# A change to a kernel

A Trainium2 kernel in raw Bass. Each change is traced through the code before it is run; then its result is given, and at the end why.

## The inputs

The reference program's inputs, by name, type and shape:

~~~text
dense_ctx: float32 [512, 16]
ids: int32 [512, 27]
tbl_0: float32 [1250, 128]
tbl_1: float32 [1000, 128]
tbl_2: float32 [12500, 128]
tbl_3: float32 [1250, 128]
tbl_4: float32 [125000, 128]
tbl_5: float32 [1000, 128]
tbl_6: float32 [12500, 128]
tbl_7: float32 [1000, 128]
tbl_8: float32 [1000, 128]
tbl_9: float32 [1250, 128]
tbl_10: float32 [1000, 128]
tbl_11: float32 [12500, 128]
tbl_12: float32 [12500, 128]
tbl_13: float32 [12500, 128]
tbl_14: float32 [12500, 128]
tbl_15: float32 [1250, 128]
tbl_16: float32 [1000, 128]
tbl_17: float32 [1000, 128]
tbl_18: float32 [1250, 128]
tbl_19: float32 [12500, 128]
tbl_20: float32 [12500, 128]
tbl_21: float32 [1250, 128]
tbl_22: float32 [1250, 128]
tbl_23: float32 [1250, 128]
tbl_24: float32 [1250, 128]
tbl_25: float32 [1000, 128]
tbl_26: float32 [1250, 128]
W_top1: float32 [367, 512]
b_top1: float32 [512]
W_top2: float32 [512, 256]
b_top2: float32 [256]
W_top3: float32 [256, 1]
~~~

## The kernel

This version passes the check below.

~~~python
from contextlib import ExitStack
import concourse.bass as bass
import concourse.mybir as mybir
import numpy as np
FP32 = mybir.dt.float32
FP32R = mybir.dt.float32r
INT32 = mybir.dt.int32
ALU = mybir.AluOpType
ACT = mybir.ActivationFunctionType
P = 128
BATCH = 512
DIM = 128
ROWS = [1250, 1000, 12500, 1250, 125000, 1000, 12500, 1000, 1000, 1250, 1000, 12500, 12500, 12500,
        12500, 1250, 1000, 1000, 1250, 12500, 12500, 1250, 1250, 1250, 1250, 1000, 1250]
NF = len(ROWS)
DENSE = 16
H1, H2 = 512, 256
TILES = BATCH // P
CHUNK = 125
SELECTED = sorted(sorted(range(NF), key=lambda f: (ROWS[f], f))[:8], key=lambda f: (ROWS[f], f))
LOOKED_UP = [f for f in range(NF) if f not in SELECTED]
SLOTS = LOOKED_UP + SELECTED
NS, NL = len(SELECTED), len(LOOKED_UP)
CHUNKS = [ROWS[f] // CHUNK for f in SELECTED]
MAX_CHUNKS = max(CHUNKS)
FIRST_CHUNK = [sum(CHUNKS[:k]) for k in range(NS + 1)]
FIRST_ONEHOT = [FIRST_CHUNK[k] - k for k in range(NS + 1)]
CHUNK_OF = [FIRST_CHUNK[k] + c for k in range(NS) for c in range(CHUNKS[k] - 1)]
SIZES = sorted(set(CHUNKS))
PER_BANK = 4
LOOKUP_GROUPS = [list(range(g, min(g + PER_BANK, NL))) for g in range(0, NL, PER_BANK)]
NG = len(LOOKUP_GROUPS)
QUAD = 32
SIDE = P // QUAD
GROUPS = P // SIDE
STEP_GROUPS = 8
STEPS = GROUPS // STEP_GROUPS
WIDTH = 4
def pack_plan():
    copies, pairs = [], []
    blocks = range(1, NF, WIDTH)
    for b0 in blocks:
        rows = min(WIDTH, NF - b0)
        copies.append((b0 * QUAD, QUAD, rows, b0))
        pairs += [(a, b) for b in range(b0, b0 + rows) for a in range(b0)]
    for r in range(1, WIDTH):
        inner = [b0 for b0 in blocks if b0 + r < NF]
        copies.append(((1 + r) * QUAD + 1, WIDTH * (QUAD + 1), len(inner), r))
        pairs += [(b0 + x, b0 + r) for b0 in inner for x in range(r)]
    return copies, pairs
COPIES, PAIRS = pack_plan()
NPAIRS = NF * (NF - 1) // 2
FEATURES = NPAIRS + DENSE
K1 = -(-FEATURES // P)
K2, K3 = H1 // P, H2 // P
WRITTEN = [sum(count * width for _, _, count, width in COPIES[:n]) for n in range(len(COPIES) + 1)]
COPIES_OF = [min(n for n, w in enumerate(WRITTEN) if w >= min((k + 1) * P, NPAIRS)) for k in range(K1)]
ROOM = max(first + step * count for first, step, count, _ in COPIES)
WARM_UP = 10
LATE = 0
ONEHOT_RING = 10
TABLE_RING = 2
IDS_RING = 3
FEED_RING = 2
def feature_rows():
    at = []
    for a, b in PAIRS:
        i, j = sorted((SLOTS[a], SLOTS[b]))
        at.append(j * (j - 1) // 2 + i)
    return at + list(range(NPAIRS, FEATURES))
def schedule():
    lookups = [("transpose", t, g) for t in range(TILES) for g in range(NG)]
    order = []
    def add(*steps):
        for step in steps:
            if step[0] == "gram" and step[2] == 0:
                while lookups and lookups[0][1] <= step[1]:
                    order.append(lookups.pop(0))
            order.append(step)
    def add_lookups():
        order.append(lookups.pop(0))
    for k in range(NS):
        add(("select", k))
        if k >= LATE:
            add_lookups()
    for t in range(TILES):
        for c in range(STEPS):
            add(("gram", t, c))
            if lookups and lookups[0][1] <= t + 1:
                add_lookups()
            if t == TILES - 1:
                add(*[[("features", t - 1)], [("layer1", t - 1)], [], [("layer2", t - 1), ("layer3", t - 1)]][c])
            elif t:
                add(("features layer1 layer2 layer3".split()[c], t - 1))
    add(*[(stage, TILES - 1) for stage in ("features", "layer1", "layer2", "layer3")])
    return order
SCHEDULE = schedule()
FEED = {step: n for n, step in enumerate(s for s in SCHEDULE if s[0] in ("select", "transpose"))}
def tower(nc, dense, ids, ids_rows, tables, w1, b1, w2, b2, w3, out):
    with ExitStack() as ctx:
        def sb(name, shape, dt=FP32):
            return ctx.enter_context(nc.sbuf_tensor(name, shape, dt))
        def ps(name, shape):
            return ctx.enter_context(nc.psum_tensor(name, shape, FP32))
        def sem(name):
            return ctx.enter_context(nc.semaphore(name))
        ids_sb = sb("ids_sb", [P, TILES, NF], INT32)
        rows_sb = sb("rows_sb", [P, TILES, NL, DIM])
        ids_all = sb("ids_all", [CHUNK, IDS_RING, BATCH], INT32)
        raw = sb("raw", [CHUNK, TABLE_RING, MAX_CHUNKS * DIM])
        hi = sb("hi", [CHUNK, TABLE_RING, MAX_CHUNKS * DIM], FP32R)
        lo = sb("lo", [CHUNK, TABLE_RING, MAX_CHUNKS * DIM], FP32R)
        onehot = sb("onehot", [CHUNK, ONEHOT_RING, BATCH], FP32R)
        onehot_last = sb("onehot_last", [CHUNK, 2, BATCH], FP32R)
        distance = sb("distance", [CHUNK, BATCH])
        number_i = sb("number_i", [CHUNK, 2, MAX_CHUNKS], INT32)
        number = sb("number", [CHUNK, 2, MAX_CHUNKS])
        minus_last = sb("minus_last", [CHUNK, 2])
        embT = sb("embT", [P, TILES, GROUPS, SIDE, QUAD])
        identity = sb("identity", [P, P])
        blocks = sb("blocks", [P, GROUPS, NF])
        square = sb("square", [P, ROOM])
        feats = sb("feats", [P, 2, K1 * P])
        featsT = sb("featsT", [P, K1 * P])
        h1T = sb("h1T", [P, K2 * P])
        h2T = sb("h2T", [P, K3 * P])
        y_sb = sb("y_sb", [1, BATCH])
        w1_sb = sb("w1_sb", [P, K1, H1])
        w2_sb = sb("w2_sb", [P, K2, H2])
        w3_sb = sb("w3_sb", [P, K3])
        b1_sb = sb("b1_sb", [P, K2])
        b2_sb = sb("b2_sb", [P, K3])
        feed = ps("feed", [P, FEED_RING, BATCH])
        gram = ps("gram", [P, 2, 2, BATCH])
        mlp = ps("mlp", [P, 2, BATCH])
        ids_in = sem("ids_in")
        gathered = [[sem(f"gathered_{t}_{g}") for g in range(NG)] for t in range(TILES)]
        table_in = [sem(f"table_in_{r}") for r in range(TABLE_RING)]
        ids_all_in = [sem(f"ids_all_in_{r}") for r in range(IDS_RING)]
        w_in = sem("w_in")
        dense_in = [sem(f"dense_in_{t}") for t in range(2)]
        out_done = sem("out_done")
        setup = sem("setup")
        number_done = sem("number_done")
        pad_done = sem("pad_done")
        hi_done = sem("hi_done")
        lo_done = sem("lo_done")
        negated = sem("negated")
        onehot_done = sem("onehot_done")
        distance_done = sem("distance_done")
        last_done = sem("last_done")
        chunk_used = sem("chunk_used")
        transposed = sem("transposed")
        feed_read = sem("feed_read")
        gram_full = sem("gram_full")
        blocks_act = sem("blocks_act")
        blocks_dve = sem("blocks_dve")
        square_done = sem("square_done")
        packed = sem("packed")
        featsT_full = sem("featsT_full")
        featsT_done = sem("featsT_done")
        l1_full = sem("l1_full")
        h1_done = sem("h1_done")
        l2_full = sem("l2_full")
        h2_done = sem("h2_done")
        l3_full = sem("l3_full")
        y_done = sem("y_done")
        def block_in(n, q):
            rows = gram[q * QUAD:(q + 1) * QUAD, n % 2, :, 0:4 * SIDE * NF]
            return rows.rearrange("p b (g m) -> p b g m", g=4)[:, :, :, q * NF:(q + 1) * NF]
        def block_out(c, q):
            rows = blocks[q * QUAD:(q + 1) * QUAD, c * STEP_GROUPS:(c + 1) * STEP_GROUPS, :]
            return rows.rearrange("p (b g) f -> p b g f", b=2)
        block = ctx.enter_context(nc.Block())
        @block.sync
        def _(sp):
            sp.dma_start(ids_sb[:, :, :], ids.rearrange("(t p) f -> p t f", p=P)).then_inc(ids_in, 16)
            def load_selected(k):
                f, n = SELECTED[k], CHUNKS[k]
                if k >= IDS_RING:
                    sp.wait_ge(onehot_done, FIRST_ONEHOT[k - IDS_RING + 1])
                    sp.wait_ge(distance_done, k - IDS_RING + 1)
                sp.dma_start(ids_all[:, k % IDS_RING, :],
                             ids_rows[f:f + 1, :].broadcast_to([CHUNK, BATCH])).then_inc(ids_all_in[k % IDS_RING], 16)
                if k < TABLE_RING:
                    return
                sp.wait_ge(hi_done, k - TABLE_RING + 1)
                sp.wait_ge(lo_done, k - TABLE_RING + 1)
                sp.dma_start(raw[:, k % TABLE_RING, 0:n * DIM],
                             tables[f].rearrange("(p c) d -> p (c d)", c=n)).then_inc(table_in[k % TABLE_RING], 16)
            load_selected(0)
            load_selected(1)
            sp.dma_start(w1_sb[:, :, :], w1.rearrange("(k p) n -> p k n", p=P)).then_inc(w_in, 16)
            sp.dma_start(w2_sb[:, :, :], w2.rearrange("(k p) n -> p k n", p=P)).then_inc(w_in, 16)
            for dst, src in ((w3_sb, w3), (b1_sb, b1), (b2_sb, b2)):
                sp.dma_start(dst[:, :], src).then_inc(w_in, 16)
            def load_dense(t):
                if t >= 2:
                    sp.wait_ge(featsT_full, t - 1)
                sp.dma_start(feats[:, t % 2, NPAIRS:FEATURES], dense[t * P:(t + 1) * P, :]).then_inc(dense_in[t % 2], 16)
            load_dense(0)
            load_dense(1)
            for k in range(2, NS):
                load_selected(k)
            load_dense(2)
            load_dense(3)
            sp.wait_ge(y_done, TILES)
            sp.dma_start(out.rearrange("n o -> o n"), y_sb[:, :]).then_inc(out_done, 16)
            sp.wait_ge(out_done, 16)
        @block.gpsimd
        def _(pool):
            for n, chunks in enumerate(SIZES):
                pool.iota(number_i[:, n, 0:chunks], pattern=[[1, chunks]], base=0,
                          channel_multiplier=chunks).then_inc(setup, 1)
            pool.memset(identity[:, :], 0.0).then_inc(setup, 1)
            constants = len(SIZES) + 1
            pool.wait_ge(setup, constants)
            pool.affine_select(out=identity[:, :], in_=identity[:, :], compare_op=ALU.not_equal, fill=1.0,
                               base=0, pattern=[[-1, P]], channel_multiplier=1).then_inc(setup, 1)
            pool.wait_ge(ids_in, 16)
            for t in range(TILES):
                for g, group in enumerate(LOOKUP_GROUPS):
                    for n in group:
                        f = LOOKED_UP[n]
                        pool.indirect_dma_start(
                            rows_sb[:, t, n, :], None, tables[f],
                            bass.IndirectOffsetOnAxis(ap=ids_sb[:, t, f:f + 1], axis=0),
                        ).then_inc(gathered[t][g], 16)
        SETUP = len(SIZES) + 2
        @block.scalar
        def _(act):
            def split_hi(k):
                n, r = CHUNKS[k], k % TABLE_RING
                act.wait_ge(table_in[r], 16 * (k // TABLE_RING + 1))
                if k >= TABLE_RING:
                    act.wait_ge(chunk_used, FIRST_CHUNK[k - TABLE_RING + 1])
                    act.wait_ge(lo_done, k - TABLE_RING + 1)
                act.activation(hi[:, r, 0:n * DIM], raw[:, r, 0:n * DIM], ACT.Copy).then_inc(hi_done, 1)
            def read_feed(step):
                n = FEED[step]
                bank = feed[:, n % FEED_RING, :]
                if step[0] == "select":
                    act.wait_ge(chunk_used, FIRST_CHUNK[step[1] + 1])
                    act.activation(embT[:, :, :, :, NL + step[1]].rearrange("p t g s -> p t s g"),
                                   bank.rearrange("p (t s g) -> p t s g", t=TILES, s=SIDE),
                                   ACT.Copy).then_inc(feed_read, 1)
                else:
                    _, t, g = step
                    group = LOOKUP_GROUPS[g]
                    act.wait_ge(transposed, t * NG + g + 1)
                    act.activation(embT[:, t, :, :, group[0]:group[-1] + 1].rearrange("p g s f -> p f s g"),
                                   bank[:, 0:len(group) * P].rearrange("p (f s g) -> p f s g", s=SIDE, g=GROUPS),
                                   ACT.Copy).then_inc(feed_read, 1)
            for k in range(TABLE_RING):
                f, n = SELECTED[k], CHUNKS[k]
                act.dma_start(raw[:, k, 0:n * DIM], tables[f].rearrange("(p c) d -> p (c d)", c=n)).then_inc(table_in[k], 16)
            def select_last(k):
                act.wait_ge(ids_all_in[k % IDS_RING], 16 * (k // IDS_RING + 1))
                size = SIZES.index(CHUNKS[k])
                if k:
                    act.wait_ge(last_done, k)
                act.activation(distance[:, :], ids_all[:, k % IDS_RING, :], ACT.Abs,
                               bias=minus_last[:, size:size + 1]).then_inc(distance_done, 1)
                act.wait_ge(distance_done, k + 1)
                if k >= 2:
                    act.wait_ge(chunk_used, FIRST_CHUNK[k - 1])
                act.activation(onehot_last[:, k % 2, :], distance[:, :], ACT.Relu,
                               bias=1.0, scale=-1.0).then_inc(last_done, 1)
            act.wait_ge(number_done, len(SIZES))
            for n, chunks in enumerate(SIZES):
                act.activation(minus_last[:, n:n + 1], number[:, n, chunks - 1:chunks], ACT.Copy,
                               scale=-1.0).then_inc(negated, 1)
            split_hi(0)
            act.wait_ge(negated, len(SIZES))
            select_last(0)
            split_hi(1)
            for step in SCHEDULE:
                if step[0] == "select":
                    if step[1] + 1 < NS:
                        select_last(step[1] + 1)
                    read_feed(step)
                    if step[1] + 2 < NS:
                        split_hi(step[1] + 2)
                elif step[0] == "transpose":
                    read_feed(step)
                elif step[0] == "gram":
                    _, t, c = step
                    n = t * STEPS + c
                    act.wait_ge(gram_full, n + 1)
                    if t and c == 0:
                        act.wait_ge(square_done, t)
                    for q in range(SIDE // 2):
                        act.activation(block_out(c, q), block_in(n, q), ACT.Copy).then_inc(blocks_act, 1)
                elif step[0] == "layer1":
                    t = step[1]
                    act.wait_ge(w_in, 16 * 5)
                    if t:
                        act.wait_ge(l2_full, K3 * t)
                    for m in range(K2):
                        if m % 2 == 0:
                            act.wait_ge(l1_full, 2 * t + m // 2 + 1)
                        act.activation(h1T[:, m * P:(m + 1) * P], mlp[:, m // 2, (m % 2) * P:(m % 2 + 1) * P],
                                       ACT.Relu, bias=b1_sb[:, m:m + 1]).then_inc(h1_done, 1)
                elif step[0] == "layer2":
                    t = step[1]
                    if t:
                        act.wait_ge(l3_full, t)
                    for m in range(K3):
                        act.wait_ge(l2_full, K3 * t + m + 1)
                        act.activation(h2T[:, m * P:(m + 1) * P], mlp[:, m, 0:P], ACT.Relu,
                                       bias=b2_sb[:, m:m + 1]).then_inc(h2_done, 1)
        @block.vector
        def _(dve):
            dve.memset(embT[:, :, :, :, NF:QUAD].rearrange("p t g s f -> p (t g s) f"), 0.0).then_inc(pad_done, 1)
            dve.memset(feats[:, :, FEATURES:K1 * P], 0.0).then_inc(pad_done, 1)
            dve.wait_ge(setup, SETUP)
            for n, chunks in enumerate(SIZES):
                dve.tensor_copy(number[:, n, 0:chunks], number_i[:, n, 0:chunks]).then_inc(number_done, 1)
            def split_lo(k):
                n, r = CHUNKS[k], k % TABLE_RING
                dve.wait_ge(hi_done, k + 1)
                dve.tensor_tensor(lo[:, r, 0:n * DIM], raw[:, r, 0:n * DIM],
                                  hi[:, r, 0:n * DIM], ALU.subtract).then_inc(lo_done, 1)
            def select(k):
                size = SIZES.index(CHUNKS[k])
                dve.wait_ge(ids_all_in[k % IDS_RING], 16 * (k // IDS_RING + 1))
                for c in range(CHUNKS[k] - 1):
                    n = FIRST_ONEHOT[k] + c
                    if n >= ONEHOT_RING:
                        dve.wait_ge(chunk_used, CHUNK_OF[n - ONEHOT_RING] + 1)
                    dve.tensor_scalar(onehot[:, n % ONEHOT_RING, :], ids_all[:, k % IDS_RING, :],
                                      number[:, size, c:c + 1], None, ALU.is_equal).then_inc(onehot_done, 1)
            dve.wait_ge(number_done, len(SIZES))
            for step in SCHEDULE:
                if step[0] == "select":
                    select(step[1])
                    if step[1] == 0:
                        split_lo(0)
                    if step[1] + 1 < NS:
                        split_lo(step[1] + 1)
                elif step[0] == "gram":
                    _, t, c = step
                    n = t * STEPS + c
                    dve.wait_ge(gram_full, n + 1)
                    if t and c == 0:
                        dve.wait_ge(square_done, t)
                    for q in range(SIDE // 2, SIDE):
                        dve.tensor_copy(block_out(c, q), block_in(n, q)).then_inc(blocks_dve, 1)
                    if c < STEPS - 1:
                        continue
                    dve.wait_ge(blocks_act, 2 * STEPS * (t + 1))
                    dve.wait_ge(blocks_dve, 2 * STEPS * (t + 1))
                    if t:
                        dve.wait_ge(packed, len(COPIES) * t)
                    dve.transpose(square[:, 0:NF * QUAD].rearrange("p (j i) -> p j i", i=QUAD),
                                  blocks[:, :, :].rearrange("p g j -> p j g")).then_inc(square_done, 1)
                    dve.wait_ge(square_done, t + 1)
                    if t >= 2:
                        dve.wait_ge(featsT_full, t - 1)
                    at = 0
                    for first, pitch, count, width in COPIES:
                        src = square[:, first:first + pitch * count].rearrange("p (r x) -> p r x", x=pitch)
                        dst = feats[:, t % 2, at:at + count * width].rearrange("p (r x) -> p r x", x=width)
                        dve.tensor_copy(dst, src[:, :, 0:width]).then_inc(packed, 1)
                        at += count * width
                elif step[0] == "features":
                    t = step[1]
                    dve.wait_ge(featsT_full, t + 1)
                    if t:
                        dve.wait_ge(l1_full, 2 * t)
                    dve.tensor_copy(featsT[:, :], mlp[:, 0, 0:K1 * P]).then_inc(featsT_done, 1)
                elif step[0] == "layer3":
                    t = step[1]
                    dve.wait_ge(l3_full, t + 1)
                    dve.tensor_copy(y_sb[:, t * P:(t + 1) * P], mlp[0:1, 0, 0:P]).then_inc(y_done, 1)
        @block.tensor
        def _(pe):
            pe.wait_ge(setup, SETUP)
            for _ in range(WARM_UP):
                pe.matmul(mlp[:, 1, 0:P], identity[:, :], identity[:, :], start=True, stop=True)
            for step in SCHEDULE:
                kind, t = step[0], step[1]
                if step in FEED:
                    n = FEED[step]
                    if n >= FEED_RING:
                        pe.wait_ge(feed_read, n - FEED_RING + 1)
                    bank = feed[:, n % FEED_RING, :]
                if kind == "select":
                    k = t
                    r = k % TABLE_RING
                    n = CHUNKS[k]
                    pe.wait_ge(hi_done, k + 1)
                    def moving(c):
                        if c == n - 1:
                            pe.wait_ge(last_done, k + 1)
                            return onehot_last[:, k % 2, :]
                        q = FIRST_ONEHOT[k] + c
                        pe.wait_ge(onehot_done, q + 1)
                        return onehot[:, q % ONEHOT_RING, :]
                    if k == 0:
                        for c in range(n):
                            pe.matmul(bank, hi[:, r, c * DIM:(c + 1) * DIM], moving(c), start=(c == 0), stop=False)
                        pe.wait_ge(lo_done, 1)
                        for c in range(n):
                            pe.matmul(bank, lo[:, r, c * DIM:(c + 1) * DIM], moving(c), start=False,
                                      stop=(c == n - 1)).then_inc(chunk_used, 1)
                        continue
                    pe.wait_ge(lo_done, k + 1)
                    for c in range(n):
                        ones = moving(c)
                        pe.matmul(bank, hi[:, r, c * DIM:(c + 1) * DIM], ones, start=(c == 0), stop=False)
                        pe.matmul(bank, lo[:, r, c * DIM:(c + 1) * DIM], ones, start=False,
                                  stop=(c == n - 1)).then_inc(chunk_used, 1)
                elif kind == "transpose":
                    g = step[2]
                    pe.wait_ge(gathered[t][g], 16 * len(LOOKUP_GROUPS[g]))
                    for x, m in enumerate(LOOKUP_GROUPS[g]):
                        last = pe.transpose(bank[:, x * P:(x + 1) * P], rows_sb[:, t, m, :], identity[:, :])
                    last.then_inc(transposed, 1)
                elif kind == "gram":
                    c = step[2]
                    n = t * STEPS + c
                    if c == 0:
                        pe.wait_ge(pad_done, 2)
                        pe.wait_ge(feed_read, 1 + max(m for s, m in FEED.items() if s[0] == "select" or s[1] == t))
                    if n >= 2:
                        pe.wait_ge(blocks_act, 2 * (n - 1))
                        pe.wait_ge(blocks_dve, 2 * (n - 1))
                    for g in range(STEP_GROUPS):
                        first = c * STEP_GROUPS + g
                        padded = embT[:, t, first, :, :].rearrange("p s f -> p (s f)")
                        four = embT[:, t, first, :, 0:NF]
                        last = pe.matmul(gram[:, n % 2, g // 4, (g % 4) * SIDE * NF:(g % 4 + 1) * SIDE * NF],
                                         padded, four, start=True, stop=True)
                    last.then_inc(gram_full, 1)
                elif kind == "features":
                    if t:
                        pe.wait_ge(y_done, t)
                    for k in range(K1):
                        if k == K1 - 1:
                            pe.wait_ge(dense_in[t % 2], 16 * (t // 2 + 1))
                        pe.wait_ge(packed, len(COPIES) * t + COPIES_OF[k])
                        last = pe.transpose(mlp[:, 0, k * P:(k + 1) * P], feats[:, t % 2, k * P:(k + 1) * P], identity[:, :])
                    last.then_inc(featsT_full, 1)
                elif kind == "layer1":
                    pe.wait_ge(w_in, 16 * 5)
                    pe.wait_ge(featsT_done, t + 1)
                    for m in range(K2):
                        for k in range(K1):
                            last = pe.matmul(mlp[:, m // 2, (m % 2) * P:(m % 2 + 1) * P], w1_sb[:, k, m * P:(m + 1) * P],
                                             featsT[:, k * P:(k + 1) * P], start=(k == 0), stop=(k == K1 - 1))
                        if m % 2:
                            last.then_inc(l1_full, 1)
                elif kind == "layer2":
                    for m in range(K3):
                        for k in range(K2):
                            pe.wait_ge(h1_done, K2 * t + max(k + 1, 2))
                            last = pe.matmul(mlp[:, m, 0:P], w2_sb[:, k, m * P:(m + 1) * P],
                                             h1T[:, k * P:(k + 1) * P], start=(k == 0), stop=(k == K2 - 1))
                        last.then_inc(l2_full, 1)
                elif kind == "layer3":
                    for k in range(K3):
                        pe.wait_ge(h2_done, K3 * t + k + 1)
                        last = pe.matmul(mlp[0:1, 0, 0:P], w3_sb[:, k:k + 1], h2T[:, k * P:(k + 1) * P],
                                         start=(k == 0), stop=(k == K3 - 1))
                    last.then_inc(l3_full, 1)
def kernel(**inputs):
    import concourse.bacc as bacc
    from concourse.bass_utils import run_bass_kernel_spmd
    def columns(v):
        return np.ascontiguousarray(np.asarray(v).reshape(-1, P).T)
    w1 = np.asarray(inputs["W_top1"])
    w1_rows = np.zeros((K1 * P, H1), w1.dtype)
    w1_rows[:FEATURES] = w1[feature_rows()]
    ids = np.ascontiguousarray(inputs["ids"])
    arrays = {
        "in_dense": np.ascontiguousarray(inputs["dense_ctx"]),
        "in_ids": ids,
        "in_ids_rows": np.ascontiguousarray(ids.T),
        **{f"in_tbl_{f}": np.ascontiguousarray(inputs[f"tbl_{f}"]) for f in range(NF)},
        "in_w1": w1_rows,
        "in_b1": columns(inputs["b_top1"]),
        "in_w2": np.ascontiguousarray(inputs["W_top2"]),
        "in_b2": columns(inputs["b_top2"]),
        "in_w3": columns(inputs["W_top3"]),
    }
    nc = bacc.Bacc("TRN2", target_bir_lowering=False, num_devices=1)
    dram = {name: nc.dram_tensor(name, a.shape, mybir.dt.from_np(a.dtype), kind="ExternalInput").ap()
            for name, a in arrays.items()}
    y = nc.dram_tensor("out_y", (BATCH, 1), FP32, kind="ExternalOutput").ap()
    tower(nc, dram["in_dense"], dram["in_ids"], dram["in_ids_rows"], [dram[f"in_tbl_{f}"] for f in range(NF)],
          dram["in_w1"], dram["in_b1"], dram["in_w2"], dram["in_b2"], dram["in_w3"], y)
    return run_bass_kernel_spmd(nc, [arrays], core_ids=[0]).results[0]["out_y"]
~~~

## The check

Each version is built for the chip and then run in the instruction-level simulator with its race detector on. The run must end, and the outputs must be finite and agree with the reference within bounds. A version can fail by a data race, a semaphore race, a deadlock, NaN or inf, wrong values, a read of memory that it has not written, or a refusal by the build. The simulator fills memory that was never written with NaN and refuses most reads of bytes that still belong to an earlier tile.

## Change 1, to the kernel above

~~~diff
--- before.py
+++ after.py
@@ -61,7 +61,6 @@
 ONEHOT_RING = 10
 TABLE_RING = 2
 IDS_RING = 3
-FEED_RING = 2
 def feature_rows():
     at = []
     for a, b in PAIRS:
@@ -95,7 +94,6 @@
     add(*[(stage, TILES - 1) for stage in ("features", "layer1", "layer2", "layer3")])
     return order
 SCHEDULE = schedule()
-FEED = {step: n for n, step in enumerate(s for s in SCHEDULE if s[0] in ("select", "transpose"))}
 def tower(nc, dense, ids, ids_rows, tables, w1, b1, w2, b2, w3, out):
     with ExitStack() as ctx:
         def sb(name, shape, dt=FP32):
@@ -130,7 +128,7 @@
         w3_sb = sb("w3_sb", [P, K3])
         b1_sb = sb("b1_sb", [P, K2])
         b2_sb = sb("b2_sb", [P, K3])
-        feed = ps("feed", [P, FEED_RING, BATCH])
+        rowsT = ps("rowsT", [P, 2, BATCH])
         gram = ps("gram", [P, 2, 2, BATCH])
         mlp = ps("mlp", [P, 2, BATCH])
         ids_in = sem("ids_in")
@@ -151,7 +149,8 @@
         last_done = sem("last_done")
         chunk_used = sem("chunk_used")
         transposed = sem("transposed")
-        feed_read = sem("feed_read")
+        lookups_read = sem("lookups_read")
+        selected_read = sem("selected_read")
         gram_full = sem("gram_full")
         blocks_act = sem("blocks_act")
         blocks_dve = sem("blocks_dve")
@@ -236,24 +235,18 @@
                     act.wait_ge(chunk_used, FIRST_CHUNK[k - TABLE_RING + 1])
                     act.wait_ge(lo_done, k - TABLE_RING + 1)
                 act.activation(hi[:, r, 0:n * DIM], raw[:, r, 0:n * DIM], ACT.Copy).then_inc(hi_done, 1)
-            def read_feed(step):
-                n = FEED[step]
-                bank = feed[:, n % FEED_RING, :]
-                if step[0] == "select":
-                    act.wait_ge(chunk_used, FIRST_CHUNK[step[1] + 1])
-                    act.activation(embT[:, :, :, :, NL + step[1]].rearrange("p t g s -> p t s g"),
-                                   bank.rearrange("p (t s g) -> p t s g", t=TILES, s=SIDE),
-                                   ACT.Copy).then_inc(feed_read, 1)
-                else:
-                    _, t, g = step
-                    group = LOOKUP_GROUPS[g]
-                    act.wait_ge(transposed, t * NG + g + 1)
-                    act.activation(embT[:, t, :, :, group[0]:group[-1] + 1].rearrange("p g s f -> p f s g"),
-                                   bank[:, 0:len(group) * P].rearrange("p (f s g) -> p f s g", s=SIDE, g=GROUPS),
-                                   ACT.Copy).then_inc(feed_read, 1)
-            for k in range(TABLE_RING):
-                f, n = SELECTED[k], CHUNKS[k]
-                act.dma_start(raw[:, k, 0:n * DIM], tables[f].rearrange("(p c) d -> p (c d)", c=n)).then_inc(table_in[k], 16)
+            def read_selected(k):
+                act.wait_ge(chunk_used, FIRST_CHUNK[k + 1])
+                act.activation(embT[:, :, :, :, NL + k].rearrange("p t g s -> p t s g"),
+                               mlp[:, k % 2, :].rearrange("p (t s g) -> p t s g", t=TILES, s=SIDE),
+                               ACT.Copy).then_inc(selected_read, 1)
+            def read_lookups(t, g):
+                group = LOOKUP_GROUPS[g]
+                act.wait_ge(transposed, t * NG + g + 1)
+                act.activation(embT[:, t, :, :, group[0]:group[-1] + 1].rearrange("p g s f -> p f s g"),
+                               rowsT[:, (t * NG + g) % 2, 0:len(group) * P].rearrange(
+                                   "p (f s g) -> p f s g", s=SIDE, g=GROUPS),
+                               ACT.Copy).then_inc(lookups_read, 1)
             def select_last(k):
                 act.wait_ge(ids_all_in[k % IDS_RING], 16 * (k // IDS_RING + 1))
                 size = SIZES.index(CHUNKS[k])
@@ -278,11 +271,11 @@
                 if step[0] == "select":
                     if step[1] + 1 < NS:
                         select_last(step[1] + 1)
-                    read_feed(step)
+                    read_selected(step[1])
                     if step[1] + 2 < NS:
                         split_hi(step[1] + 2)
                 elif step[0] == "transpose":
-                    read_feed(step)
+                    read_lookups(step[1], step[2])
                 elif step[0] == "gram":
                     _, t, c = step
                     n = t * STEPS + c
@@ -380,15 +373,13 @@
                 pe.matmul(mlp[:, 1, 0:P], identity[:, :], identity[:, :], start=True, stop=True)
             for step in SCHEDULE:
                 kind, t = step[0], step[1]
-                if step in FEED:
-                    n = FEED[step]
-                    if n >= FEED_RING:
-                        pe.wait_ge(feed_read, n - FEED_RING + 1)
-                    bank = feed[:, n % FEED_RING, :]
                 if kind == "select":
                     k = t
                     r = k % TABLE_RING
                     n = CHUNKS[k]
+                    bank = mlp[:, k % 2, :]
+                    if k >= 2:
+                        pe.wait_ge(selected_read, k - 1)
                     pe.wait_ge(hi_done, k + 1)
                     def moving(c):
                         if c == n - 1:
@@ -414,15 +405,19 @@
                 elif kind == "transpose":
                     g = step[2]
                     pe.wait_ge(gathered[t][g], 16 * len(LOOKUP_GROUPS[g]))
+                    n = t * NG + g
+                    if n >= 2:
+                        pe.wait_ge(lookups_read, n - 1)
                     for x, m in enumerate(LOOKUP_GROUPS[g]):
-                        last = pe.transpose(bank[:, x * P:(x + 1) * P], rows_sb[:, t, m, :], identity[:, :])
+                        last = pe.transpose(rowsT[:, n % 2, x * P:(x + 1) * P], rows_sb[:, t, m, :], identity[:, :])
                     last.then_inc(transposed, 1)
                 elif kind == "gram":
                     c = step[2]
                     n = t * STEPS + c
                     if c == 0:
                         pe.wait_ge(pad_done, 2)
-                        pe.wait_ge(feed_read, 1 + max(m for s, m in FEED.items() if s[0] == "select" or s[1] == t))
+                        pe.wait_ge(selected_read, NS)
+                        pe.wait_ge(lookups_read, NG * (t + 1))
                     if n >= 2:
                         pe.wait_ge(blocks_act, 2 * (n - 1))
                         pe.wait_ge(blocks_dve, 2 * (n - 1))
~~~

### Trace

1. Hunks in diff order.
 - Constants: `FEED_RING` and the `FEED` map go.
 - PSUM: `feed` [128, 2, 512] becomes `rowsT` [128, 2, 512].
 - Semaphores: `feed_read` splits into `lookups_read` and `selected_read`.
 - Scalar queue, first hunk: `read_feed` becomes `read_selected`, which reads `mlp[:, k % 2, :]`, and `read_lookups`, which reads `rowsT[:, (t * NG + g) % 2, ...]`. The same hunk deletes the loop `for k in range(TABLE_RING): ... act.dma_start(raw[:, k, 0:n * DIM], ...).then_inc(table_in[k], 16)`.
 - Scalar queue, second hunk: the calls in the schedule loop are renamed.
 - Tensor queue: the ring wait at the top goes. Select writes `mlp[:, k % 2, :]` behind `selected_read`, transpose writes `rowsT` behind `lookups_read`, and gram waits on both.

2. Numbers. The tables with 1000 rows are f = 1, 5, 7, 8, 10, 16, 17, 25, exactly eight, so `SELECTED` is those. Every entry of `CHUNKS` is 8, `SIZES` is [8], and `FIRST_CHUNK` is 0, 8, ..., 64. NL = 19 and NG = 5, with groups of 4, 4, 4, 4, 3.

3. PSUM space: `rowsT` takes 2 banks, `gram` 4 and `mlp` 2, which is 8 banks of 2 KiB, as before. A lookup group writes at most 4 * 128 = 512 fp32 columns, one bank. Space is unchanged.

4. Does sharing `mlp` with the selects collide with the dense layers? The warm-up writes `mlp[:, 1, 0:P]` on the tensor queue, and select 1 later writes the same bank with `start=(c == 0)`; matmuls start and complete in program order. For k = 2 the tensor queue waits for `selected_read` >= 1, the read of bank 0 for k = 0; for k = 7 it waits for 6, so the read for k = 5 is done. The first dense use of `mlp` is the features transpose for t = 0. It follows gram (0, 0) on the same queue, and that has `pe.wait_ge(selected_read, NS)`, 8. All eight reads are therefore over, and this question ends at that wait.

5. Is the scalar read of a select bank ordered after its last matmul? `act.wait_ge(chunk_used, FIRST_CHUNK[k + 1])` gives 8 for k = 0 and 64 for k = 7. `chunk_used` rises once per lo matmul, eight per table, and the increments sit on the matmuls themselves. While bank k % 2 is read, select k + 1 writes the other bank. The increment attached to the producing matmul orders this read.

6. Lookup ring: `n = t * NG + g`. `lookups` is popped from the front, so transposes run with n = 0, 1, ..., 19 on both queues. n = 0 and 1 need no wait; n = 2 waits for `lookups_read` >= 1 and n = 19 for 18. Each read waits for `transposed` >= n + 1. `add` empties all lookups of tile t before gram (t, 0), so `lookups_read` >= NG * (t + 1), 5 for t = 0 and 20 for t = 3, can be reached by work ahead of it on the queue. The ring itself is sound.

7. New operands: the scalar engine reads fp32 from PSUM and writes SBUF `embT`. The access patterns keep the partition in dim 0, and `rearrange` of 512 as (4, 4, 32) matches the `embT` slice. The Trainium skill gives ScalarE PSUM reads as legal for any dtype at element alignment, and the offsets are multiples of 4 bytes.

8. Now the deleted DMA loop. It wrote `raw[:, 0, 0:1024]` and `raw[:, 1, 0:1024]` from tables 1 and 5, raising `table_in[0]` and `table_in[1]` to 16. Who writes those bytes now? On the sync queue, `load_selected(k)` issues the `ids_all` DMA, then has `if k < TABLE_RING: return`. With `TABLE_RING = 2`, calls 0 and 1 return before any table DMA. No hunk touches the sync block, and the hunk line offsets (236 to 235, 278 to 271) agree with the printed line counts, leaving no room for an unseen insertion between them. The Pool queue fills only `rows_sb`. No instruction loads tables 0 and 1 of the ring.

9. Follow the scalar queue. It first meets `act.wait_ge(number_done, 1)`, met by the vector copy, then writes `minus_last`, raising `negated` to 1. `split_hi(0)` then has `act.wait_ge(table_in[r], 16 * (k // TABLE_RING + 1))` with r = 0, k = 0: `table_in[0]` >= 16, now at 0.

10. Can a later load supply that count? The only remaining increment of `table_in[0]` that could come first is `load_selected(2)`. Before its DMA it has `sp.wait_ge(hi_done, k - TABLE_RING + 1)`, that is `hi_done` >= 1. `hi_done` is raised only by the activation in `split_hi`, and call 0 sits behind the scalar wait. Sync waits for `hi_done` >= 1, scalar waits for `table_in[0]` >= 16, and each needs the other. The cycle holds on every timing.

11. The rest of the queues: the vector engine completes the seven one-hots of `select(0)` (ring of 10, no wait), then `split_lo(0)` waits for `hi_done` >= 1. The tensor engine finishes the warm-up and stops at `pe.wait_ge(hi_done, 1)` in select 0. The gathers on the Pool queue finish. Nobody raises `hi_done`.

12. Does something else fail before that stop? Up to there the instructions are iota, memset, affine_select, the constant copies, weight, dense and id DMAs, gathers, warm-up matmuls and seven one-hots, none with altered ordering. No unwritten `raw` byte is read, because the wait guards the read. No output is produced.

13. Weighing: the PSUM re-division and split counters hold. The deleted initial table loads leave `table_in[0]` at 0 and close a cycle between the scalar and sync queues, certain on every schedule and met before any new PSUM access. The forecast is a deadlock.

Verdict before the run: it deadlocks (chance of passing: 2 in 100).

### Result

The version deadlocked.

~~~text
DeadlockException: Deadlock detected!
simulate(): machine quiescent with 16 timeline(s) still parked — deadlock:
  Core 0: ACT waits for SP, SP waits for ACT.
  Core 0: ACT is stuck at I-345 (Activation, kernel.py:237): table_in_0 (Sem121) is 0 and m
~~~

## Trying a fix

Steps 8 to 10 found it: ACT's I-345 is the Activation of `split_hi(0)`, and `table_in_0` at 0 leaves its wait for 16 unmet; the message is cut after "and m". The repair must restore both initial loads, `table_in[1]` included, ahead of ACT's waits.

~~~diff
--- before.py
+++ after.py
@@ -248,4 +248,7 @@
                                    "p (f s g) -> p f s g", s=SIDE, g=GROUPS),
                                ACT.Copy).then_inc(lookups_read, 1)
+            for k in range(TABLE_RING):
+                f, n = SELECTED[k], CHUNKS[k]
+                act.dma_start(raw[:, k, 0:n * DIM], tables[f].rearrange("(p c) d -> p (c d)", c=n)).then_inc(table_in[k], 16)
             def select_last(k):
                 act.wait_ge(ids_all_in[k % IDS_RING], 16 * (k // IDS_RING + 1))
~~~

The two DMAs raise `table_in[0]` and `table_in[1]` to 16 with no wait before them, so `split_hi(0)` can raise `hi_done` and release `load_selected(2)`. The later load of each slot waits for `hi_done` and `lo_done`, hence follows the first load. The PSUM banks stay at 8. The remaining risk is a hidden fault in the shared `mlp` banks, but `selected_read` orders each reuse and reaches 8 before the first features transpose. Chance of passing: 95 in 100.

The patched version passed the check.

The pass confirms that the deleted loads were the fault, and that the divided PSUM banks and split counters pass the check; the patched version was not run on a chip. The patch cures the fault and gives up no part of the PSUM change. `load_selected` was another place to mend: it could issue the first two loads itself, with its ring waits kept for `k >= TABLE_RING`.

## Why change 1 failed

The rule comes from the code: a wait needs an increment that can be reached without passing that wait. Before the change the scalar queue issued the first load of each ring slot ahead of all its waits, and that is what made the early return in `load_selected` safe for its first two calls.

A chip would hang too (not run): the Trainium skill's page on debugging hangs lists an unsatisfiable set of semaphore waits as a usual cause of hangs at kernel level.

The trace in hindsight. Steps 8 to 10 decided it. Step 11 is loosely worded, and false if "no wait" is taken to cover every wait, in "the seven one-hots of `select(0)` (ring of 10, no wait)": `select` first has `dve.wait_ge(ids_all_in[k % IDS_RING], 16 * (k // IDS_RING + 1))`, met by the DMA of `load_selected(0)`; only the ring wait is absent. Step 8 is false in "The Pool queue fills only `rows_sb`": that queue writes `number_i` and `identity` as well. Only its DMAs are confined to `rows_sb`, and none of its instructions writes `raw`, so the conclusion stands. The pass of the patched version bears out steps 4 to 6 on the `mlp` and `rowsT` rings, as far as the check reaches.

To carry over. When a change removes, moves or replaces a block of code, list every statement in the old block, issued DMAs included, and for each semaphore they raised check that every remaining wait can still get its full count from increments that can be reached without passing that wait.
